# A change to a kernel

A Trainium2 kernel in raw Bass. Each change is traced through the code before it is run; then its result is given, and at the end why.

## The inputs

The reference program's inputs, by name, type and shape:

~~~text
x: float32 [1, 256, 256]
ctx_768: float32 [1, 4096, 192]
mask_1x1xSxS2_bk0: bool [1, 1, 256, 4096]
L0_xattn_ln_gamma: float32 [256]
L0_xattn_ln_beta: float32 [256]
L0_xattn_Wq: float32 [256, 1024]
L0_xattn_Wkv: float32 [192, 2048]
L0_xattn_Wo: float32 [1024, 256]
L0_xattn_bo: float32 [256]
L0_attn_Wqkv_w: float32 [768, 256]
L0_attn_Wqkv_b: float32 [768]
L0_attn_proj: float32 [24, 16]
L0_attn_out_w: float32 [256, 256]
L0_attn_out_b: float32 [256]
L0_ffn_w_q: float32 [2048, 256]
L0_ffn_keys: float32 [8, 64, 2, 128]
L0_ffn_expert_down: float32 [4096, 256]
L0_ffn_expert_up: float32 [4096, 256]
L0_ffn_norm_w: float32 [256]
L1_xattn_Wq: float32 [256, 256]
L1_xattn_bq: float32 [256]
L1_xattn_Wk: float32 [192, 256]
L1_xattn_bk: float32 [256]
L1_xattn_Wv: float32 [192, 256]
L1_xattn_bv: float32 [256]
L1_attn_wq: float32 [256, 256]
L1_attn_bq: float32 [256]
L1_attn_wk: float32 [256, 256]
L1_attn_bk: float32 [256]
L1_attn_wv: float32 [256, 256]
L1_attn_bv: float32 [256]
L1_attn_wo: float32 [256, 256]
L1_attn_bo: float32 [256]
L1_ffn_W_gate_router: float32 [256, 8]
L1_ffn_expert_bias: float32 [8]
L1_ffn_Wg: float32 [8, 256, 192]
L1_ffn_Wu: float32 [8, 256, 192]
L1_ffn_Wd: float32 [8, 192, 256]
L1_ffn_Wg_s: float32 [256, 192]
L1_ffn_Wu_s: float32 [256, 192]
L1_ffn_Wd_s: float32 [192, 256]
~~~

## The kernel

This version passes the check below. Parts that the changes do not touch are left out, as marked.

~~~python
from contextlib import ExitStack
import numpy as np
import concourse.bass as bass
from concourse import mybir
ACT = mybir.ActivationFunctionType
ALU = mybir.AluOpType
AX = mybir.AxisListType
F32 = mybir.dt.float32
BF16 = mybir.dt.bfloat16
U32 = mybir.dt.uint32
I32 = mybir.dt.int32
U8 = mybir.dt.uint8
P = 128
T = 256
TT = T // P
D = 256
DC = D // P
CD = 192
S2 = 4096
GRP = 64
GROUPS = S2 // GRP
BLK = 512
KT_PER = BLK // P
TILES = (4, 3)
OFFSET = (0, 4 * P)
TURN = sum(TILES) * P
# ... lines 27 to 35 left out
EH, NK = 8, 64
GS = 16
HALF = P // GS // 2
# ... lines 39 to 51 left out
class Chain:
    def __init__(self, eng, sem):
        self.eng, self.sem, self.n = eng, sem, 0
    def __call__(self, ins):
        self.n += 1
        ins.then_inc(self.sem, 1)
        self.eng.wait_ge(self.sem, self.n)
def build(nc, a, out):
    with ExitStack() as ctx:
        def sb(name, shape, dt=F32):
            return ctx.enter_context(nc.sbuf_tensor(name, shape, dt))
        def sem(name):
            return ctx.enter_context(nc.semaphore(name))
        banks = ctx.enter_context(nc.psum_tensor("bank", [P, 8, 512], F32))
        bank = [banks[:, i, :] for i in range(8)]
# ... lines 67 to 94 left out
        prob = region_g[:, 2048:4096].rearrange("p (b e k) -> p b e k", b=2, e=2)
        mask_w = region_g[:, 5952:8192].rearrange("p (t w) -> p t w", t=TT)
        oT = region_g[:, 2048:4096].rearrange("p (c n) -> p c n", c=8)
        wo = sb("wo", [P, 8, D])
        qT = sb("qT", [P, 8, T])
        qT_flat = qT[:, :, :].rearrange("p m q -> p (m q)")
        region_u = sb("region_u", [P, 8192])
        alpha = region_u[:, 5248:7296].rearrange("p (m t e d) -> p m t e d", m=XP, t=TT, e=2)
        l_T = region_u[:, 7296:7552]
        l_rep = region_u[:, 7552:7808].rearrange("p (t g k) -> p t g k", t=TT, g=4)
        pick_pair = region_u[:, 7808:8064].rearrange("p (j n) -> p j n", j=2)
        region_d = sb("region_d", [P, 8192])
        probT = region_d[:, 4096:8192].rearrange("p (b e k q) -> p b e k q", b=2, e=2, k=KT_PER)
        wqk2 = region_u[:, 0:2048].rearrange("p (c n) -> p c n", c=DC)
        wv2 = region_u[:, 2048:2560].rearrange("p (c n) -> p c n", c=DC)
        wo2 = region_u[:, 2560:3072].rearrange("p (c n) -> p c n", c=DC)
        proj = region_u[:, 3072:3200]
        minus_half = region_u[:, 3200:3328]
        band = region_u[:, 3328:3840].rearrange("p (t k) -> p t k", t=TT)
        mixT = region_u[:, 3840:4224]
        def part(region, at, size):
            return region[:, at:at + size]
        q2T = part(region_a, 0, 1024).rearrange("p (c n) -> p c n", c=4)
        k2T = part(region_a, 1024, 1024).rearrange("p (c n) -> p c n", c=4)
        q2sq = part(region_a, 2048, 1024).rearrange("p (c n) -> p c n", c=4)
        k2sq = part(region_a, 3072, 1024).rearrange("p (c n) -> p c n", c=4)
        fq = part(region_a, 4096, 1024).rearrange("p (t h m) -> p t h m", t=TT, h=LH)
        fk = part(region_a, 5120, 1024).rearrange("p (t h m) -> p t h m", t=TT, h=LH)
        fqT = part(region_a, 6144, 1024).rearrange("p (c n) -> p c n", c=4)
        fkT = part(region_a, 7168, 1024).rearrange("p (c n) -> p c n", c=4)
        p2 = part(region_a, 8192, 4096).rearrange("p (b g t k) -> p b g t k", b=2, g=4, t=TT)
        p2T = [part(region_a, at, 2048).rearrange("p (g k) -> p g k", g=4) for at in (12288, 2048)]
        mixed = part(region_g, 0, 3072).rearrange("p (b g n) -> p b g n", b=2, g=4)
        v2 = part(region_g, 3072, TT * LH * 32).rearrange("p (t h d) -> p t h d", t=TT, h=LH)
        lin = part(region_g, 4672, TT * D).rearrange("p (t h d) -> p t h d", t=TT, h=LH)
        pvhT = part(region_g, 5184, 2048).rearrange("p (c w n) -> p c w n", c=4, w=2)
# ... lines 131 to 137 stand in the diff
        w_sim = sb("w_sim", [P, DC, 2 * EH * NK])
        hidden = region_g[:, :].rearrange("p (h t) -> p h t", h=ET)
        hidden_sh = region_g[:, :].rearrange("p (h t s n) -> p t s h n", h=ET, t=TT, s=2)
        w_sim_flat = w_sim[:, :, :].rearrange("p c n -> p (c n)")
        hot_lo = [part(region, at, GS * P // 2).bitcast(BF16).rearrange("p (l s) -> p l s", s=GS)
                  for region, at in ((region_a, 0), (region_a, 1024), (w_sim_flat, 0))]
        hot_hi = [part(region, at, 3 * GS * ET // 2).bitcast(BF16).rearrange("p (w h s) -> p w h s", w=3, s=GS)
                  for region, at in ((region_a, 2048), (region_a, 2816), (w_sim_flat, 1024))]
        hit_hi = [part(region_a, at, GS * ET // 2).bitcast(BF16).rearrange("p (h s) -> p h s", s=GS)
                  for at in (4096, 4352, 4608)]
        iota_h = part(region_a, 6400, GS * P // 2).bitcast(BF16).rearrange("p (l s) -> p l s", s=GS)
        chosen_h = part(region_a, 7424, 5 * P // 2).bitcast(BF16).rearrange("p (k n) -> p k n", k=5)
        rest_w = part(region_a, 7744, P)
        iota = part(region_a, 5120, P)
        chosenT = part(region_a, 5248, 3 * P).rearrange("p (s n) -> p s n", s=3)
        top = part(region_a, 5632, TT * 2 * EH * 8).rearrange("p (t g k) -> p t g k", t=TT, g=2 * EH)
        top_i = part(region_a, 5888, TT * 2 * EH * 8).bitcast(U32).rearrange("p (t g k) -> p t g k", t=TT, g=2 * EH)
        top_h = part(region_a, 6144, TT * EH * 8).bitcast(BF16).rearrange("p (t g k) -> p t g k", t=TT, g=2 * EH)
        iota_8 = part(region_a, 7872, 4).bitcast(BF16)
        pairs = part(region_a, 0, TT * EH * 64).rearrange("p (t h k) -> p t h k", t=TT, h=EH)
        pick = part(region_a, 1024, 512).bitcast(BF16).rearrange("p (k j) -> p k j", j=8)
        best = part(region_a, 2048, P).rearrange("p (t k) -> p t k", t=TT)
        best_i = part(region_a, 2176, P).bitcast(U32).rearrange("p (t k) -> p t k", t=TT)
        rank_i = part(region_a, 2304, 2 * P).bitcast(U32).rearrange("p (s t k) -> p s t k", s=2, t=TT)
        rank = part(region_a, 2560, P).bitcast(BF16).rearrange("p (s n) -> p s n", s=2)
        side = part(region_a, 2816, 2 * P).rearrange("p (s t k) -> p s t k", s=2, t=TT)
        expert = part(region_a, 3072, P).rearrange("p (t k) -> p t k", t=TT)
        expert_i = part(region_a, 3200, P).bitcast(U32).rearrange("p (t k) -> p t k", t=TT)
        split_i = part(region_a, 3328, 2 * P).bitcast(U32).rearrange("p (s t k) -> p s t k", s=2, t=TT)
        chosen = part(region_a, 3584, 6 * P).rearrange("p (s t c n) -> p s t c n", s=3, t=TT, c=2)
        wq4 = part(qT_flat, 0, 512).rearrange("p (c n) -> p c n", c=DC)
        wk4T = part(qT_flat, 512, 2 * (CD + 1)).rearrange("p (c n) -> p c n", c=DC)
        wv4a = part(qT_flat, 898, D)
        wv4b = part(qT_flat, 1154, D)[0:CD - P + 1]
        ctxT_a = region_d[:, 0:S2]
        ctxT_b = region_d[:, S2:2 * S2]
# ... lines 174 to 205 left out
        wg6 = part(region_u, 0, DC * FALL).rearrange("p (c n) -> p c n", c=DC)
        wu6 = part(region_u, DC * FALL, DC * FALL).rearrange("p (c n) -> p c n", c=DC)
# ... lines 208 to 239 left out
        x_in, ident_in, columns_in, weights_in, mask_in, small_in, wkv_in, wo_in = (
            sem(n) for n in ("x_in", "ident_in", "columns_in", "weights_in", "mask_in", "small_in", "wkv_in", "wo_in"))
        rows_in, bias_added = sem("rows_in"), sem("bias_added")
        ctx_landed = sem("ctx_landed")
        dve_step = sem("dve_step")
        consts_set = sem("consts_set")
        blocks_seen, blocks_counted, range_set = sem("blocks_seen"), sem("blocks_counted"), sem("range_set")
        xn_ready, xnT_psum, xnT_ready = sem("xn_ready"), sem("xnT_psum"), sem("xnT_ready")
        q_psum, q_ready = sem("q_psum"), sem("q_ready")
        bias_ready, kv_psum, k_ready, v_ready = (
            sem(n) for n in ("bias_ready", "kv_psum", "k_ready", "v_ready"))
        s_ready, nm_blk_ready, nm_ready, diff_ready, prob_ready, alpha_ready = (
            sem(n) for n in ("s_ready", "nm_blk_ready", "nm_ready", "diff_ready", "prob_ready", "alpha_ready"))
        pT_psum, pT_even, pT_odd, o_psum, o_scaled, o_added = (
            sem(n) for n in ("pT_psum", "pT_even", "pT_odd", "o_psum", "o_scaled", "o_added"))
        l_scaled, l_added, run_kept = sem("l_scaled"), sem("l_added"), sem("run_kept")
        l_ready, lT_psum, lT_ready, recip_psum, pick_in = (
            sem(n) for n in ("l_ready", "lT_psum", "lT_ready", "recip_psum", "pick_in"))
        oT_ready, y_psum, x_ready = sem("oT_ready"), sem("y_psum"), sem("x_ready")
        var_ready, root_ready = sem("var_ready"), sem("root_ready")
        stored = sem("stored")
        late_w_in, ctxT_in, ctx_rows_in, masks5_in, moe_in, moe_small_in = (
            sem(n) for n in ("late_w_in", "ctxT_in", "ctx_rows_in", "masks5_in", "moe_in", "moe_small_in"))
        q4_psum, q4_ready, qk4_psum, qk4_ready = (
            sem(n) for n in ("q4_psum", "q4_ready", "qk4_psum", "qk4_ready"))
        s4_psum, nm4_ready, diff4_ready, p4_ready, alpha4_ready, p4T_psum, p4T_ready0, p4T_ready1, o4_psum, o4_added = (
            sem(n) for n in ("s4_psum", "nm4_ready", "diff4_ready", "p4_ready", "alpha4_ready", "p4T_psum",
                             "p4T_ready0", "p4T_ready1", "o4_psum", "o4_added"))
        v5_ready = sem("v5_ready")
        reps_set, folded5_psum, folded5_ready, r5_ready, p5T_second = (
            sem(n) for n in ("reps_set", "folded5_psum", "folded5_ready", "r5_ready", "p5T_second"))
        o4_normed, o4T_psum, o4T_ready, ones4_set = (
            sem(n) for n in ("o4_normed", "o4T_psum", "o4T_ready", "ones4_set"))
        qkv5_psum, qkv5_ready, s5_psum, s5_ready, p5_ready, p5T_psum, p5T_ready, o5_psum = (
            sem(n) for n in ("qkv5_psum", "qkv5_ready", "s5_psum", "s5_ready", "p5_ready", "p5T_psum", "p5T_ready",
                             "o5_psum"))
        router_psum, router_exp, up6_psum, silu_ready, h6_ready, down6_psum, expert_added = (
            sem(n) for n in ("router_psum", "router_exp", "up6_psum", "silu_ready", "h6_ready",
                             "down6_psum", "expert_added"))
        up_in = sem("up_in")
        sim_in, experts_in, wsim_psum, wsim_ready, iota_in = (
            sem(n) for n in ("sim_in", "experts_in", "wsim_psum", "wsim_ready", "iota_in"))
        sim_psum, down_psum, gelu_ready, chosen_ready, chosenT_psum = (
            sem(n) for n in ("sim_psum", "down_psum", "gelu_ready", "chosen_ready", "chosenT_psum"))
        hit_ready, hot_ready, mixw_psum, hidden_ready = (
            sem(n) for n in ("hit_ready", "hot_ready", "mixw_psum", "hidden_ready"))
        lin_in, norm_done = sem("lin_in"), sem("norm_done")
        qk2_psum, q2_ready, k2_ready, v2_psum, v2_ready = (
            sem(n) for n in ("qk2_psum", "q2_ready", "k2_ready", "v2_psum", "v2_ready"))
        fq_psum, fk_psum, k_maxed, k_stab_ready, fq_arg, fk_arg, fq_ready, fk_ready = (
            sem(n) for n in ("fq_psum", "fk_psum", "k_maxed", "k_stab_ready", "fq_arg", "fk_arg", "fq_ready", "fk_ready"))
        pvhT_ready, turned_psum = sem("pvhT_ready"), sem("turned_psum")
        s2_psum, s2_ready, p2_ready, p2T_psum, p2T_even, p2T_odd, pv2_psum = (
            sem(n) for n in ("s2_psum", "s2_ready", "p2_ready", "p2T_psum", "p2T_even", "p2T_odd", "pv2_psum"))
        fT_psum, fqT_ready, fkT_ready, mix_psum, mix_ready, hv_psum = (
            sem(n) for n in ("fT_psum", "fqT_ready", "fkT_ready", "mix_psum", "mix_ready", "hv_psum"))
        gap_ready, gap_exp, att_ready, attT_psum, attT_ready = (
            sem(n) for n in ("gap_ready", "gap_exp", "att_ready", "attT_psum", "attT_ready"))
        norms = [0]
        def refine_rstd(dve, step):
            step(nc.vector.reciprocal(rstd[:, :], root[:, :]))
            step(nc.vector.scalar_tensor_tensor(newton[:, :], var[:, :], -0.5, rstd[:, :], ALU.mult, ALU.mult))
            step(nc.vector.tensor_tensor(newton[:, :], newton[:, :], rstd[:, :], ALU.mult))
            step(nc.vector.scalar_tensor_tensor(rstd[:, :], newton[:, :], 1.5, rstd[:, :], ALU.add, ALU.mult))
        def take_root(act, nth):
            act.wait_ge(var_ready, nth)
            nc.scalar.activation(root[:, :], var[:, :], ACT.Sqrt).then_inc(root_ready, 1)
        def layer_norm(dve, step, src, dst, after):
            for t in range(TT):
                ins = nc.vector.bn_stats(bn[:, t], src(t))
            step(ins)
            for t in range(TT):
                ins = nc.vector.bn_aggr(mv[:, t], bn[:, t])
            step(ins)
            nc.vector.tensor_scalar(var[:, :], mv[:, :, 1], *SCALE_AND_EPS[norms[0]], ALU.mult, ALU.add).then_inc(var_ready, 1)
            norms[0] += 1
            dve.wait_ge(root_ready, norms[0])
            refine_rstd(dve, step)
            for t in range(TT):
                ins = nc.vector.tensor_scalar(dst[:, t], src(t), mv[:, t, 0:1], rstd[:, t:t + 1],
                                              ALU.subtract, ALU.mult)
                ins.then_inc(after, 1)
        def within(b, last):
            return nc.s_assert_within(b, 0, last)
        def kept(t):
# ... lines 325 to 330 left out
        def turn_xn(pe, nth, into, spare=0, spare_bank=7):
            for k in range(spare):
                nc.tensor.transpose(bank[spare_bank][:, k % 4 * P:(k % 4 + 1) * P], ident[:, :], ident[:, :])
            for t in range(TT):
                pe.wait_ge(xn_ready, TT * (nth - 1) + t + 1)
                for c in range(DC):
                    mm = nc.tensor.transpose(into[c][:, t * P:(t + 1) * P],
                                             xn[:, t, c * P:(c + 1) * P], ident[:, :])
                    if t == TT - 1:
                        mm.then_inc(xnT_psum, 1)
        def turn_and_project(pe, nth, src, banks, w, into):
# ... lines 342 to 353 left out
            mm.then_inc(y_psum, 1)
# ... lines 355 to 362 left out
        def keep_second(banks):
            nc.vector.tensor_copy(x_res[:, 1], bank[banks[1]][:, 0:D]).then_inc(x_ready, 1)
        block = ctx.enter_context(nc.Block())
        @block.sync
        def _(sp):
            sp.dma_start(x_res[:, :, :], a["x"].rearrange("(t p) d -> p t d", p=P)).then_inc(x_in, 16)
            sp.dma_start(ident[:, :], a["ident"]).then_inc(ident_in, 16)
            sp.dma_start(mask_w.bitcast(U32)[:, :, 0:S2 // 4],
                         a["mask"].rearrange("(t p) w -> p t w", p=P)).then_inc(mask_in, 16)
            sp.dma_start(columns[:, :], a["columns"]).then_inc(columns_in, 16)
            sp.dma_start(wq, a["Wq"].rearrange("(c p) n -> p c n", p=P)).then_inc(weights_in, 16)
            sp.dma_start(blk_ends[:, :], a["block_ends"]).then_inc(small_in, 16)
            sp.dma_start(wkv[:, 0, :], a["Wkv"][0:P]).then_inc(wkv_in, 16)
            for k in range(2):
                own, cols = slice(64 * k, 64 * k + 64), slice(1024 * k, 1024 * k + 1024)
                sp.dma_start(wkv[own, 1, cols], a["Wkv"][P:CD, cols]).then_inc(wkv_in, 16)
            sp.wait_ge(range_set, 1)
            first = sp.value_load(rng_i[0:1, 0:1], min_val=0, max_val=GROUPS - 1)
            def load_block(at, stage):
                size = TILES[stage] * P
                sp.dma_start(ctx_a[:, 0:size], a["ctxT"][0:P, bass.ds(at, size)]).then_inc(ctx_landed, 16)
                for k in range(2):
                    sp.dma_start(ctx_b[64 * k:64 * k + 64, 0:size], a["ctxT"][P:CD, bass.ds(at, size)]
                                 ).then_inc(ctx_landed, 16)
            load_block(within(first * GRP, S2 - GRP), 0)
            n_turns = sp.value_load(rng_i[0:1, 1:2], min_val=1, max_val=NTURN)
            sp.dma_start(pick_pair, a["pick_pair"].rearrange("p (j n) -> p j n", j=2)).then_inc(pick_in, 16)
            sp.dma_start(rows[:, :], a["rows"].partition_broadcast(P)).then_inc(rows_in, 16)
            with sp.Fori(0, n_turns) as i:
                sp.wait_ge(kv_psum, i * (2 * XP) + XP)
                load_block(within(first * GRP + i * TURN + OFFSET[1], S2 + PAD - BLK), 1)
                sp.wait_ge(kv_psum, i * (2 * XP) + 2 * XP)
                load_block(within(first * GRP + (i + 1) * TURN, S2 + PAD - BLK), 0)
            sp.dma_start(wo[:, :, :], a["Wo"].rearrange("(c p) n -> p c n", p=P)).then_inc(wo_in, 16)
            for dst, name in ((wqk2, "wqk2"), (wv2, "wv2"), (wo2, "wo2")):
                sp.dma_start(dst, a[name].rearrange("(c p) n -> p c n", p=P)).then_inc(lin_in, 16)
# ... lines 399 to 410 stand in the diff
                             ).then_inc(up_in, 16)
            sp.dma_start(wq4, a["wq4"].rearrange("(c p) n -> p c n", p=P)).then_inc(late_w_in, 16)
            sp.dma_start(wk4T, a["wk4T"].rearrange("(c p) n -> p c n", p=P)).then_inc(late_w_in, 16)
            sp.dma_start(wv4a, a["wv4"][0:P]).then_inc(late_w_in, 16)
            sp.dma_start(wv4b, a["wv4"][P:CD + 1]).then_inc(late_w_in, 16)
            sp.dma_start(ctx_rows, a["ctx"].rearrange("(k p) d -> p k d", p=P)).then_inc(ctx_rows_in, 16)
            for w, name in enumerate(("wq5", "wk5", "wv5", "wo5")):
                sp.dma_start(w5[:, w], a[name].rearrange("(c p) n -> p c n", p=P)).then_inc(late_w_in, 16)
            sp.wait_ge(mixw_psum, 4 * HALF)
            sp.dma_start(ctxT_a, a["ctxT"][0:P, 0:S2]).then_inc(ctxT_in, 16)
            for k in range(2):
                sp.dma_start(ctxT_b[64 * k:64 * k + 64], a["ctxT"][P:CD, 0:S2]).then_inc(ctxT_in, 16)
            sp.wait_ge(x_ready, 5)
            sp.dma_start(keep5, a["keep5"].rearrange("p (t n) -> p t n", t=TT)).then_inc(masks5_in, 16)
            sp.dma_start(fill5, a["fill5"].rearrange("p (t n) -> p t n", t=TT)).then_inc(masks5_in, 16)
            sp.dma_start(wr6, a["wr6"].rearrange("(c p) n -> p c n", p=P)).then_inc(moe_small_in, 16)
            sp.dma_start(ebias6, a["ebias6"].partition_broadcast(P)).then_inc(moe_small_in, 16)
            sp.dma_start(iota6, a["iota"][:, 0:MOE]).then_inc(moe_small_in, 16)
            sp.dma_start(wg6, a["wg6"].rearrange("(c p) n -> p c n", p=P)).then_inc(moe_in, 16)
            sp.dma_start(wu6, a["wu6"].rearrange("(c p) n -> p c n", p=P)).then_inc(moe_in, 16)
            full = FALL // P
            sp.dma_start(wd6[:, 0:full], a["wd6"][0:full * P].rearrange("(m p) n -> p m n", p=P)).then_inc(moe_in, 16)
            sp.dma_start(wd6[0:FALL - full * P, full], a["wd6"][full * P:FALL]).then_inc(moe_in, 16)
            for t in range(TT):
                sp.wait_ge(x_ready, 10 + t)
                sp.dma_start(out.rearrange("(t p) d -> p t d", p=P)[:, t], x_res[:, t, :]).then_inc(stored, 16)
            sp.wait_ge(stored, 32)
        @block.tensor
        def _(pe):
            pe.wait_ge(ident_in, 16)
            pe.wait_ge(consts_set, 2)
            turn_xn(pe, 1, (bank[0], bank[1]))
            for k in range(14):
                nc.tensor.transpose(bank[3][:, k % 4 * P:(k % 4 + 1) * P], ident[:, :], ident[:, :])
            pe.wait_ge(blocks_seen, 1)
            for t in range(TT):
# ... lines 447 to 528 left out
                    keys_and_values(1, tiles)
                    for p in range(XP):
                        own_or_kept = tiles if p >= 2 else tiles_kept
                        scores(p, 0, tiles, base8, base32)
                        if p == XP - 1:
                            values(p - 2, own_or_kept, base8, base16)
                        if p >= 1:
                            turn(p - 1, 1, tiles, base16, base32)
                        if p < XP - 1:
                            values(p - 2, own_or_kept, base8, base16)
                        scores(p, 1, tiles, base8, base32)
                        turn(p, 0, tiles, base16, base32)
                        if p + 2 < XP:
                            keys_and_values(p + 2, tiles)
            values(-2, TILES[1], n_turns * 16, n_turns * 32)
            turn(-1, 1, TILES[1], n_turns * 32, n_turns * 64)
            pe.wait_ge(l_ready, 1)
            for t in range(TT):
                mm = nc.tensor.transpose(bank[0][:, t * P:(t + 1) * P], l_rep[:, t].rearrange("p g k -> p (g k)"),
                                         ident[:, :])
            mm.then_inc(lT_psum, 1)
            pe.wait_ge(k_ready, n_turns * (2 * XP))
            pe.wait_ge(v_ready, n_turns * (2 * XP))
            pe.wait_ge(pick_in, 16)
            pe.wait_ge(lT_ready, 1)
            for j in range(2):
                for g in range(4):
                    own = slice(32 * g, 32 * g + 32)
                    mm = nc.tensor.matmul(bank[g][:, j * T:(j + 1) * T], lhsT=pick_pair[own, j, :], rhs=l_T[own, :],
                                          start=True, stop=True)
            mm.then_inc(recip_psum, 1)
            values(-1, TILES[1], n_turns * 16, n_turns * 32)
            pe.wait_ge(wo_in, 16)
            for c in range(8):
                pe.wait_ge(oT_ready, c + 1)
                for t in range(TT):
# ... lines 565 to 582 stand in the diff
                                          lhsT=wqk2[:, c, m * P:(m + 1) * P], rhs=xnT[:, c, :],
                                          start=c == 0, stop=c == DC - 1)
                if m % 2:
                    mm.then_inc(qk2_psum, 1)
            for t in range(TT):
                dst = bank[0][:, t * D:(t + 1) * D]
                for c in range(DC):
                    mm = nc.tensor.matmul(dst, lhsT=xnT[:, c, t * P:(t + 1) * P], rhs=wv2[:, c, :],
                                          start=c == 0, stop=c == DC - 1)
            mm.then_inc(v2_psum, 1)
            def of_head(x, g, c, cols):
                return x[32 * g:32 * g + 32, c, cols]
            def scores2(c):
                if c == 1:
                    pe.wait_ge(s2_ready, 4)
                if c >= 2:
                    pe.wait_ge(mix_ready, 4 * (c - 1))
                for t in range(TT):
                    for g in range(4):
                        mm = nc.tensor.matmul(bank[4 + g][:, t * T:(t + 1) * T],
                                              lhsT=of_head(q2T, g, c, slice(t * P, (t + 1) * P)),
                                              rhs=of_head(k2T, g, c, slice(0, T)), start=True, stop=True)
                        if t == TT - 1:
                            mm.then_inc(s2_psum, 1)
            pe.wait_ge(q2_ready, 4)
            pe.wait_ge(k2_ready, 4)
            scores2(0)
            for x2, sq, ready, psum, first in ((q2T, q2sq, q2_ready, fq_psum, 2), (k2T, k2sq, k2_ready, fk_psum, 0)):
                pe.wait_ge(ready, 5)
                if x2 is k2T:
                    pe.wait_ge(v2_ready, 1)
                for t in range(TT):
                    for c in range(4):
                        dst = bank[first + t][:, c * P:(c + 1) * P]
                        nc.tensor.matmul(dst, lhsT=x2[:, c, t * P:(t + 1) * P], rhs=proj, start=True, stop=False)
                        mm = nc.tensor.matmul(dst, lhsT=sq[:, c, t * P:(t + 1) * P], rhs=minus_half,
# ... lines 619 to 676 left out
                mm.then_inc(turned_psum, 1)
            pe.wait_ge(fq_ready, 2)
            turn_features(fq, 2)
            scores2(1)
            pe.wait_ge(fk_arg, 2)
            turn2(0, 0)
            turn2(0, 1)
            pe.wait_ge(fk_ready, 2)
            pe.wait_ge(fqT_ready, 2)
            turn_features(fk, 2)
            turn2(0, 2)
            pe.wait_ge(fkT_ready, 2)
            products(0)
            turn2(0, 3)
            for c in range(2):
                scores2(c + 2)
                values2(c)
                mixed_values(c)
                turn2(c + 1, 0)
                turn2(c + 1, 1)
                products(c + 1)
                turn2(c + 1, 2)
                turn2(c + 1, 3)
            turn2(3, 0)
            products(3)
            values2(2)
            mixed_values(2)
            for g in range(1, 4):
                turn2(3, g)
            pe.wait_ge(mix_ready, 16)
            for c in range(3):
                turn_back(c)
            values2(3)
            mixed_values(3)
            turn_back(3)
            for k in range(10):
# ... lines 713 to 721 stand in the diff
                        mm = nc.tensor.matmul(bank[2 + 2 * t + half][:, :], lhsT=xnT[:, c, t * P:(t + 1) * P],
                                              rhs=w_sim[:, c, half * 512:(half + 1) * 512],
                                              start=c == 0, stop=c == DC - 1)
                    mm.then_inc(sim_psum, 1)
            pe.wait_ge(experts_in, 32)
            for e in range(ET):
                b = e // 2
                if e % 2 == 0 and b >= 4:
                    pe.wait_ge(gelu_ready, b - 3)
                for c in range(DC):
                    mm = nc.tensor.matmul(bank[(6, 7, 0, 1)[b % 4]][:, (e % 2) * T:(e % 2 + 1) * T],
                                          lhsT=downT[:, c, e * P:(e + 1) * P], rhs=xnT[:, c, :],
                                          start=c == 0, stop=c == DC - 1)
                if e % 2:
                    mm.then_inc(down_psum, 1)
                if e == ET - 7:
                    pe.wait_ge(chosen_ready, 3)
                    for k in range(3):
                        for t in range(TT):
                            mm = nc.tensor.transpose(bank[2 + t][:, k * P:(k + 1) * P],
                                                     chosen[:, k, t].rearrange("p c n -> p (c n)"), ident[:, :])
                    mm.then_inc(chosenT_psum, 1)
            pe.wait_ge(gelu_ready, ET // 2 - 2)
            add_residual((6, 7))
            def mix_weights(n):
                pe.wait_ge(hot_ready, n + 1)
                if n == 2:
                    pe.wait_ge(gelu_ready, ET // 2)
                if n >= 3:
                    pe.wait_ge(hidden_ready, n - 2)
                for s in range(GS):
                    for w in range(3):
                        for k in range(2):
                            own = slice(64 * k, 64 * k + 64)
                            mm = nc.tensor.matmul(
                                bank[MIXED[n % 3] + k][:, :].rearrange("p (h s) -> p h s", h=ET)[:, :, s],
# ... lines 758 to 776 left out
            mm.then_inc(y_psum, 1)
# ... lines 778 to 784 left out
            turn_xn(pe, 4, (bank[0], bank[1]))
# ... lines 786 to 876 left out
            mm.then_inc(y_psum, 1)
# ... lines 878 to 887 left out
            turn_xn(pe, 5, (bank[0], bank[1]), spare=4)
# ... lines 889 to 930 left out
            turn_xn(pe, 6, (bank[0], bank[1]), spare=26)
# ... lines 932 to 940 left out
            def gate_and_up(n):
# ... lines 942 to 945 left out
                for w, at in ((wg6, 0), (wu6, T)):
                    for c in range(DC):
                        mm = nc.tensor.matmul(bank[b][0:size, at:at + T], lhsT=w[:, c, m * P:m * P + size],
# ... lines 949 to 966 left out
            def down_shared():
                pe.wait_ge(h6_ready, FT)
                pe.wait_ge(expert_added, 3)
                for t in range(TT):
                    nc.tensor.matmul(bank[ACCS[0][t]][:, 0:D], lhsT=h6[:, MOE, t * P:(t + 1) * P], rhs=wd6[:, MOE, :],
                                     start=True, stop=False)
                    nc.tensor.matmul(bank[ACCS[0][t]][:, 0:D], lhsT=h6[0:REM, FT - 1, t * P:(t + 1) * P],
                                     rhs=wd6[0:REM, FT - 1, :], start=False, stop=True).then_inc(y_psum, 1)
# ... lines 975 to 980 left out
        def _(act):
# ... lines 982 to 1000 left out
                act.wait_ge(kv_psum, base8 + (p + 1))
                nc.scalar.copy(keys[:, p, 0:tiles * P], bank[2 * slot_of("kv", p)][:, 0:tiles * P]).then_inc(k_ready, 1)
            def exps(p, t, tiles, base16, base32):
                u, s = 2 * p + t, slot_of(p, t)
                act.wait_ge(nm_ready, base16 + (u + 1))
                if u >= 2:
                    act.wait_ge(pT_psum, base32 + 2 * u)
                for e in range(2):
                    nc.scalar.activation(prob[:, u % 2, e, 0:tiles * P], bank[2 * s + e][:, 0:tiles * P], ACT.Exp,
                                         scale=-1.0, bias=nm_new[:, p, t, e:e + 1],
                                         accum_out=l_blk[:, p, t, e:e + 1]).then_inc(prob_ready, 1)
                act.wait_ge(diff_ready, base16 + (u + 1))
                nc.scalar.activation(alpha[:, p, t], m_diff[:, p, t, :].unsqueeze(2).to_broadcast([P, 2, XD]), ACT.Exp
                                     ).then_inc(alpha_ready, 1)
            with act.Fori(0, n_turns) as i:
                for stage in range(2):
                    tiles = TILES[stage]
                    base8 = act.snap(i * 16 + 8 * stage)
                    base16 = act.snap(i * 32 + 16 * stage)
                    base32 = act.snap(i * 64 + 32 * stage)
                    copy_keys(0, tiles, base8)
                    for e in range(2):
                        turned_half(-1, 1, e, TILES[1 - stage], base32)
                    copy_keys(1, tiles, base8)
                    for p in range(XP):
                        if p == XP - 1:
                            exps(p, 0, tiles, base16, base32)
                        if p >= 1:
                            for e in range(2):
                                turned_half(p - 1, 1, e, tiles, base32)
                        if p < XP - 1:
                            exps(p, 0, tiles, base16, base32)
                        exps(p, 1, tiles, base16, base32)
                        turned_half(p, 0, 0, tiles, base32)
                        if p + 2 < XP:
                            copy_keys(p + 2, tiles, base8)
# ... lines 1037 to 1046 stand in the diff
                act.wait_ge(qk2_psum, 3 + m // 2)
                ins = nc.scalar.activation(k2T[:, m, :], bank[4 + m // 2][:, (m % 2) * T:(m % 2 + 1) * T], ACT.Identity,
                                           bias=qk_bias[:, 4 + m:5 + m], scale=0.5).then_inc(k2_ready, 1)
            act.wait_ge(k2_ready, 4)
            nc.scalar.activation(k2sq, k2T, ACT.Square).then_inc(k2_ready, 1)
            def exp_features(arg, ready, f):
                for t in range(TT):
                    act.wait_ge(arg, t + 1)
                    nc.scalar.activation(f[:, t, :, 0:LM], f[:, t, :, 0:LM], ACT.Exp).then_inc(ready, 1)
            def copy_features(nth, first, fT, ready):
                for k in range(2):
                    act.wait_ge(fT_psum, nth + k)
                    nc.scalar.activation(fT[:, 2 * k:2 * k + 2, :],
                                         bank[first + k][:, :].rearrange("p (c n) -> p c n", c=2),
                                         ACT.Identity, bias=qk_bias[:, 8:9]).then_inc(ready, 1)
            def exps2(c, g):
                h = 4 * c + g
                act.wait_ge(s2_ready, h + 1)
                for t in range(TT):
                    own = p2[:, c % 2, g, t, :]
                    ins = nc.scalar.activation(own, own, ACT.Exp, scale=-1.0, bias=nm2[:, t, h:h + 1],
                                               accum_out=sum2[:, t, h:h + 1])
                ins.then_inc(p2_ready, 1)
            def copy_p2T(c, g):
                act.wait_ge(p2T_psum, 4 * c + g + 1)
                if c >= 2 and g == 0:
                    act.wait_ge(pv2_psum, c - 1)
                nc.scalar.copy(p2T[c % 2][:, g, :], bank[0][:, :]).then_inc(p2T_even, 1)
            def copy_values(c):
                act.wait_ge(hv_psum, c + 1)
                nc.scalar.copy(pvhT[:, c], bank[2 + c % 2][:, :].rearrange("p (w n) -> p w n", w=2)
                               ).then_inc(pvhT_ready, 1)
            for g in range(4):
                exps2(0, g)
            exp_features(fq_arg, fq_ready, fq)
            copy_features(1, 2, fqT, fqT_ready)
            exp_features(fk_arg, fk_ready, fk)
            copy_p2T(0, 0)
            copy_features(3, 2, fkT, fkT_ready)
            copy_p2T(0, 2)
            for g in range(4):
                exps2(1, g)
            for c in (1, 2):
                copy_p2T(c, 0)
                exps2(c + 1, 0)
                copy_values(c - 1)
                exps2(c + 1, 1)
                copy_p2T(c, 2)
                exps2(c + 1, 2)
                exps2(c + 1, 3)
            copy_p2T(3, 0)
            copy_values(2)
            copy_p2T(3, 2)
            act.wait_ge(gap_ready, 1)
            nc.scalar.activation(stat[:, 1], stat[:, 0], ACT.Exp, scale=-1.0).then_inc(gap_exp, 1)
            copy_values(3)
# ... lines 1103 to 1108 stand in the diff
                                 ).then_inc(xnT_ready, 1)
            for b in range(ET // 2):
                act.wait_ge(down_psum, b + 1)
                nc.scalar.activation(hidden[:, 2 * b:2 * b + 2, :],
                                     bank[(6, 7, 0, 1)[b % 4]][:, :].rearrange("p (e t) -> p e t", e=2), ACT.Gelu
                                     ).then_inc(gelu_ready, 1)
            take_root(act, 4)
            act.wait_ge(folded5_psum, 1)
            nc.scalar.copy(wvo5[:, :, :], bank[2][:, :].rearrange("p (c n) -> p c n", c=DC)).then_inc(folded5_ready, 1)
            keep_first(act, 4, (6, 7))
            act.wait_ge(xnT_psum, 7)
            nc.scalar.copy(xnT[:, 0, :], bank[0][:, 0:T]).then_inc(xnT_ready, 1)
            act.wait_ge(folded5_psum, 2)
            nc.scalar.copy(wqk5[:, :, :], bank[3][:, :].rearrange("p (c n) -> p c n", c=DC)).then_inc(folded5_ready, 1)
            act.wait_ge(qk4_psum, 1)
            nc.scalar.copy(qk_a, bank[3][:, 0:T]).then_inc(qk4_ready, 1)
            def exps4(u):
                t = u % TT
                act.wait_ge(nm4_ready, u + 1)
                if u >= 2:
                    act.wait_ge(p4T_psum, 2 * (u - 1))
                for half in range(2):
                    nc.scalar.activation(p4[:, u % 2, half * 512:(half + 1) * 512], bank[2 * (u % 2) + half][:, :],
                                         ACT.Exp, bias=shift4[:, t:t + 1], accum_out=sum4[:, u, half:half + 1]
                                         ).then_inc(p4_ready, 1)
                act.wait_ge(diff4_ready, u + 1)
                nc.scalar.activation(alpha4[:, u:u + 1], diff4[:, u:u + 1], ACT.Exp).then_inc(alpha4_ready, 1)
            def copy_p4T(u):
                act.wait_ge(p4T_psum, 2 * u + 1)
                if u >= 2:
                    act.wait_ge(o4_psum, u - 1)
                nc.scalar.copy(p4T[:, u % 2, 0:512], bank[4][:, :]).then_inc(p4T_ready0, 1)
            for t in range(TT):
                exps4(t)
                copy_p4T(t)
            for i in range(1, UNITS // TT):
# ... lines 1145 to 1176 left out
        def _(dve):
# ... lines 1178 to 1194 left out
            def find_range():
                dve.wait_ge(small_in, 16)
                dve.wait_ge(blocks_counted, 1)
                def at(k, size):
                    return rng[:, k:k + size]
                counted, ends, more = at(0, GROUPS), at(GROUPS, 2 * GROUPS), at(3 * GROUPS, NTURN)
                both, begin, minus_span, n, last = (at(3 * GROUPS + NTURN + k, size) for k, size in
# ... lines 1202 to 1265 left out
            with dve.Fori(0, n_turns) as i:
                for stage in range(2):
# ... lines 1268 to 1271 left out
                    at = within(first * GRP + i * TURN + OFFSET[stage], (S2 - BLK, S2)[stage])
                    nc.vector.tensor_scalar(bias_h[:, :, 0:tiles * P], mask_b[:, :, bass.ds(at, tiles * P)], -1.0, -MASKED,
# ... lines 1274 to 1312 left out
            dve.wait_ge(y_psum, 1)
# ... lines 1314 to 1433 left out
            dve.wait_ge(y_psum, 2)
# ... lines 1435 to 1442 left out
            for t in range(TT):
                for half in range(2):
                    dve.wait_ge(sim_psum, 2 * t + half + 1)
                    sims = [bank[2 + 2 * t + half][:, k * NK:(k + 1) * NK] for k in range(EH)]
                    for k in range(EH):
                        ins = nc.vector.max(top[:, t, half * EH + k, :], sims[k])
                    step(ins)
                    for k in range(EH):
                        ins = nc.vector.max_index(top_i[:, t, half * EH + k, :], top[:, t, half * EH + k, :], sims[k])
# ... lines 1452 to 1454 left out
            for t in range(TT):
                ins = nc.vector.tensor_tensor(pairs[:, t].rearrange("p h (a b) -> p h a b", a=8),
                                              sided[:, t, :, 0, :].unsqueeze(3).to_broadcast([P, EH, 8, 8]),
                                              sided[:, t, :, 1, :].unsqueeze(2).to_broadcast([P, EH, 8, 8]), ALU.add)
            step(ins)
            for t in range(TT):
                for h in range(EH):
                    ins = nc.vector.max(best[:, t, h * 8:(h + 1) * 8], pairs[:, t, h, :])
            step(ins)
            for t in range(TT):
                for h in range(EH):
# ... lines 1466 to 1473 left out
            for k in range(2):
# ... lines 1475 to 1478 left out
                step(nc.vector.tensor_tensor(picked, picked, keys.unsqueeze(2).to_broadcast([P, TT * EH, 8, 8]),
                                             ALU.mult))
                step(nc.vector.tensor_reduce(side[:, k].rearrange("p t k -> p (t k)"), pick, AX.X, ALU.add))
            step(nc.vector.scalar_tensor_tensor(expert, side[:, 0], float(NK), side[:, 1], ALU.mult, ALU.add))
# ... lines 1483 to 1509 left out
            def weigh(n):
                dve.wait_ge(mixw_psum, 2 * n + 2)
                b = MIXED[n % 3]
                t, at = n // HALF, n % HALF * GS
                own = hidden_sh[:, t, :, :, at:at + GS]
# ... lines 1515 to 1527 left out
            dve.wait_ge(y_psum, 3)
# ... lines 1529 to 1596 left out
            dve.wait_ge(y_psum, 4)
# ... lines 1598 to 1684 left out
            for t in range(TT):
                dve.wait_ge(y_psum, 5 + t)
# ... lines 1687 to 1701 left out
def laid_out(i):
# ... lines 1703 to 1715 left out
    a = {
# ... lines 1717 to 1725 left out
        "w_q": f["L0_ffn_w_q"], "keysT": np.ascontiguousarray(f["L0_ffn_keys"].transpose(3, 0, 2, 1).reshape(P, -1)),
# ... lines 1727 to 1759 left out
~~~

## The check

Each version is built for the chip and then run in the instruction-level simulator with its race detector on. The run must end, and the outputs must be finite and agree with the reference within bounds. A version can fail by a data race, a semaphore race, a deadlock, NaN or inf, wrong values, a read of memory that it has not written, or a refusal by the build. The simulator fills memory that was never written with NaN and refuses most reads of bytes that still belong to an earlier tile.

## Change 1, to the kernel above

~~~diff
--- before.py
+++ after.py
@@ -131,7 +131,8 @@
         att = part(region_g, 4160, TT * D).rearrange("p (t h d) -> p t h d", t=TT, h=LH)
         att_flat = part(region_g, 4160, TT * D).rearrange("p (t n) -> p t n", t=TT)
         attT = sb("attT", [P, DC, T])
-        w_q3 = part(region_d, 0, 4096).rearrange("p (g d) -> p g d", g=2 * EH)
+        w_q3 = [part(region, at, 2 * EH * P).rearrange("p (g d) -> p g d", g=2 * EH)
+                for region, at in ((region_d, 0), (region_u, 5248))]
         keysT = part(region_u, 4224, 1024)
         downT = region_d[:, :].rearrange("p (c e) -> p c e", c=DC)
         up = region_u[:, :].rearrange("p (h d) -> p h d", h=ET)
@@ -399,12 +400,15 @@
             for dst, name in ((proj, "proj"), (minus_half, "minus_half"), (mixT, "mixT"), (qk_bias[:, :], "qk_bias")):
                 sp.dma_start(dst, a[name]).then_inc(lin_in, 16)
             sp.dma_start(band, a["band"].rearrange("p (t k) -> p t k", t=TT)).then_inc(lin_in, 16)
-            sp.dma_start(w_q3, a["w_q"].rearrange("(g p) d -> p g d", p=P)).then_inc(sim_in, 16)
+            sp.dma_start(w_q3[0], a["w_q"].rearrange("(g p) d -> p g d", p=P)[:, :, 0:P]).then_inc(sim_in, 16)
             sp.dma_start(keysT, a["keysT"]).then_inc(sim_in, 16)
-            sp.wait_ge(wsim_psum, 4)
+            sp.wait_ge(y_psum, 1)
+            sp.dma_start(w_q3[1], a["w_q"].rearrange("(g p) d -> p g d", p=P)[:, :, P:D]).then_inc(sim_in, 16)
+            sp.wait_ge(wsim_psum, 2)
             for c in range(DC):
                 sp.dma_start(downT[:, c], a["downT"][c * P:(c + 1) * P]).then_inc(experts_in, 16)
             sp.wait_ge(x_ready, 3)
+            sp.wait_ge(wsim_psum, 4)
             sp.dma_start(iota, a["iota"]).then_inc(iota_in, 16)
             for c in range(2):
                 sp.dma_start(up[:, c * 16:(c + 1) * 16], a["up"].rearrange("(h l) d -> l h d", l=P)[:, c * 16:(c + 1) * 16]
@@ -565,18 +569,19 @@
                     mm = nc.tensor.matmul(bank[4 + t][:, 0:D], lhsT=oT[:, c, t * P:(t + 1) * P], rhs=wo[:, c, :],
                                           start=c == 0, stop=c == 7)
             mm.then_inc(y_psum, 1)
-            pe.wait_ge(sim_in, 32)
-            for c in range(DC):
+            def key_weights(c):
                 for g in range(2 * EH):
                     mm = nc.tensor.matmul(bank[(3, 2, 6, 7)[2 * c + g // EH]][:, (g % EH) * NK:(g % EH + 1) * NK],
-                                          lhsT=w_q3[:, g, c * P:(c + 1) * P], rhs=keysT[:, g * NK:(g + 1) * NK],
+                                          lhsT=w_q3[c][:, g, :], rhs=keysT[:, g * NK:(g + 1) * NK],
                                           start=True, stop=True)
                     if g % EH == EH - 1:
                         mm.then_inc(wsim_psum, 1)
-            turn_xn(pe, 2, (bank[0], bank[1]))
+            pe.wait_ge(sim_in, 32)
+            key_weights(0)
+            turn_xn(pe, 2, (bank[0], bank[1]), spare=4)
             pe.wait_ge(lin_in, 128)
             pe.wait_ge(xnT_ready, 4)
-            pe.wait_ge(wsim_ready, 4)
+            pe.wait_ge(wsim_ready, 2)
             for m in range(8):
                 for c in range(DC):
                     mm = nc.tensor.matmul(bank[2 + m // 2][:, (m % 2) * T:(m % 2 + 1) * T],
@@ -713,9 +718,12 @@
                 nc.tensor.transpose(bank[2][:, k % 4 * P:(k % 4 + 1) * P], ident[:, :], ident[:, :])
             pe.wait_ge(bias_added, 2)
             turn_and_project(pe, 1, att_flat, (0, 1), wo2, (2, 3))
-            turn_xn(pe, 3, (bank[0], bank[1]), spare=26)
+            pe.wait_ge(sim_in, 48)
+            key_weights(1)
+            turn_xn(pe, 3, (bank[0], bank[1]), spare=4, spare_bank=5)
             pe.wait_ge(xnT_ready, 6)
             pe.wait_ge(x_ready, 3)
+            pe.wait_ge(wsim_ready, 4)
             for t in range(TT):
                 for half in range(2):
                     for c in range(DC):
@@ -1037,10 +1045,12 @@
             for e in range(2):
                 turned_half(-1, 1, e, TILES[1], n_turns * 64)
             take_root(act, 2)
-            for k in range(4):
+            def copy_key_weights(k):
                 act.wait_ge(wsim_psum, k + 1)
                 nc.scalar.copy(w_sim[:, k // 2, (k % 2) * 512:(k % 2 + 1) * 512], bank[(3, 2, 6, 7)[k]][:, :]
                                ).then_inc(wsim_ready, 1)
+            copy_key_weights(0)
+            copy_key_weights(1)
             act.wait_ge(xnT_psum, 3)
             nc.scalar.copy(xnT[:, 0, :], bank[0][:, 0:T]).then_inc(xnT_ready, 1)
             for m in range(4):
@@ -1103,6 +1113,8 @@
             act.wait_ge(attT_psum, 1)
             nc.scalar.copy(attT[:, 0, :], bank[0][:, 0:T]).then_inc(attT_ready, 1)
             take_root(act, 3)
+            copy_key_weights(2)
+            copy_key_weights(3)
             keep_first(act, 3, (2, 3))
             act.wait_ge(xnT_psum, 5)
             nc.scalar.activation(xnT[:, 0, :], bank[0][:, 0:T], ACT.Copy, scale=column("L0_ffn_norm_w", 0)
~~~

### Trace

1. The hunks in diff order.
 - Views: `w_q3` becomes two views of 2 * 8 * 128 = 2048 fp32 columns, region_d 0:2048 and region_u 5248:7296. It was one view, region_d 0:4096.
 - SP: `w_q3[0]` and `keysT` go out on `sim_in`. Then come `wait_ge(y_psum, 1)`, `w_q3[1]` on `sim_in`, and `wait_ge(wsim_psum, 2)` before downT. A `wait_ge(wsim_psum, 4)` is added before iota and up.
 - PE, first place: `key_weights(c)` is defined and `key_weights(0)` runs after `sim_in` 32, into banks 3 and 2. `turn_xn(pe, 2, ...)` gains four spare transposes into bank 7. The `wsim_ready` wait drops from 4 to 2.
 - PE, second place: a wait for `sim_in` 48, then `key_weights(1)` into banks 6 and 7. Spares fall from 26 in bank 7 to 4 in bank 5. A `wsim_ready` 4 wait is added.
 - ACT: copies 0 and 1 stay. Copies 2 and 3 move to after `take_root(act, 3)`.

2. Shapes and sources. For c=0 the DMA takes `[:, :, 0:P]` of a [128, 16, 256] arrangement into [128, 16, 128]. For c=1 it takes `P:D`, the same shape. `w_q3[c][:, g, :]` is [128, 128], and `keysT[:, g*NK:(g+1)*NK]` is [128, 64] out of 1024 = 16 * 64 columns. The old lhsT columns were `c * P:(c + 1) * P`, so the halves match. Each DMA run is 512 bytes and contiguous. Values and legality agree.

3. Does `w_q3[1]` overwrite something live at region_u 5248:7296? That range is exactly `alpha`, while `l_T` begins at 7296 and keysT ends at 4224 + 1024 = 5248. The linear attention inputs end with mixT at 4224. The printed ACT write of alpha is in the turn loop. Its rescaling consumers are in unprinted lines, but the normalised `oT` is waited through `pe.wait_ge(oT_ready, c + 1)` up to 8 before the matmuls whose last one increments `y_psum`. SP's `wait_ge(y_psum, 1)` stands after that chain. No conflict shows in the printed lines.

4. Is the early downT load safe? downT covers region_d 0:8192. Its c=0 half replaces w_q3[0], and its c=1 half replaces probT at 4096:8192. `wsim_psum` 2 comes from the last matmul of `key_weights(0)` (g=15). The Trainium skill's TensorE page states that matmuls complete in program order, so that increment also follows the last `values(-1, ...)` reads of probT. w_q3[1] is not in region_d. This closes.

5. Are up and iota safe? `up` covers all of region_u, including keysT and w_q3[1], both read by `key_weights(1)`. The new `sp.wait_ge(wsim_psum, 4)` follows its g=15 matmul and precedes both up DMAs. This closes.

6. PSUM at the first place. key_weights(0): g=0..7 writes bank 3, g=8..15 bank 2, so `wsim_psum` goes 1, 2. ACT copies both and gives `wsim_ready` 2. PE waits for 2 before m=0 writes bank 2. The four spares write bank 7 at columns 0, 128, 256 and 384. The old code wrote the same bank at the same point with key weights, and the next listed use is PE's own scores2(0), so no ACT or DVE reader is between. The readers of the softmax phase precede the oT chain of step 3.

7. PSUM at the second place. Before turn_back, banks 6 and 7 hold scores2(3) or its products, and `pe.wait_ge(mix_ready, 16)` precedes turn_back. Some lines around products are left out. key_weights(1) gives `wsim_psum` 3 and 4. ACT's k=2 and k=3 copies read banks 6 and 7 into `w_sim[:, 1]`. The bank 5 spares and key_weights(1) follow the same `mix_ready` 16 and also the `att_ready` 1 wait in `turn_and_project`, which DVE raises after its reads of what turn_back wrote in banks 4 to 7. `wait_ge(wsim_ready, 4)` precedes both the similarity matmuls, which read w_sim, and the down matmuls in banks 6 and 7. This likely closes.

8. Can these waits form a cycle? SP needs `y_psum` 1, which needs `wo_in` and oT, whose DMAs SP issued earlier. PE then needs `sim_in` 32, whose first two DMAs were issued before SP's wait. At the second place PE needs 48, and the third DMA needs only `y_psum` 1. ACT takes root 3 after the projection, then waits `wsim_psum` 3, which PE reaches without the xn of norm 3, because key_weights(1) precedes turn_xn 3. SP's `wsim_psum` 4 comes after `x_ready` 3, and neither needs iota or up. No cycle is seen.

9. Which increments can meet PE's `wait_ge(sim_in, 32)`? Before the change two DMAs fed `sim_in`, 16 + 16 = 32, so 32 was the whole total. Now three feed it, for a total of 48. The question is whether the third is held until PE has passed the 32 wait.
 The PE order is: the last Wo matmul, `mm.then_inc(y_psum, 1)`, then `pe.wait_ge(sim_in, 32)`. SP's order is: issue w_q3[0], issue keysT, `sp.wait_ge(y_psum, 1)`, issue w_q3[1]. SP is released by an increment that stands before the PE wait, not after it. SP has no wait on `sim_in` of its own, so it does not know that the first two have landed.

10. Numbers for one schedule. w_q3[0] has delivered 16 and keysT 12 when `y_psum` becomes 1. SP issues w_q3[1], and four of its engine completions arrive: 16 + 12 + 4 = 32. PE passes and reads a keysT that is partly unwritten.

11. Does the SP queue close this? The Trainium skill's DMA page says that completion is not FIFO per issuing engine and that HWDGE spreads a DMA over up to 16 engines that finish independently. It warns that two DMAs in flight on one semaphore let a wait pass through the later one's early completions. All three destinations have 128 partitions, so k is 16. One shared issuing queue therefore does not order them.

12. Could another wait have made the first two complete before `y_psum` 1? `pe.wait_ge(wo_in, 16)` concerns wo, issued earlier, and says nothing of `sim_in`. The oT chain does not use keysT or w_q3. The `lin_in` 128 wait comes later on PE and is another semaphore. Nothing printed orders them. The other new wait, `sim_in` 48, equals the total of three and is sound.

13. Weighing. Memory reuse, banks, shapes and the wait graph hold on the printed lines. The remaining fault is the partial wait at 32, with the third DMA's increments unordered against it. The missing order is there on every schedule, though wrong data needs a late keysT or w_q3[0]. A detector that checks which increments can meet a wait should flag it ahead of any data symptom. The underlying data race on keysT is the second possibility. A pass remains possible if the detector treats one queue's completions as ordered. The forecast is a semaphore race on `sim_in`.

Verdict before the run: it fails with a semaphore race (chance of passing: 24 in 100).

### Result

The version failed with a semaphore race.

~~~text
SemaphoreRace: SP (I-156) increments semaphore 197:sim_in from 32 to 48 and is not ordered after PE (I-1371)'s wait for it >= 32, which can be met by SP (I-153) (incremented it to 16), SP (I-154) (incremented it to 32) and also by SP (I-154) (incremented it to 32) and this update: on hardware the wait may pass after either.
~~~

## Trying a fix

Steps 9 to 11 found this fault. I-153 and I-154 load `w_q3[0]` and `keysT`, for 16 and 32; the update to 48 is the `w_q3[1]` load, and I-1371 is `pe.wait_ge(sim_in, 32)`. SP must see 32 itself before it issues that third load.

~~~diff
--- before.py
+++ after.py
@@ -404,4 +404,5 @@
             sp.dma_start(keysT, a["keysT"]).then_inc(sim_in, 16)
             sp.wait_ge(y_psum, 1)
+            sp.wait_ge(sim_in, 32)
             sp.dma_start(w_q3[1], a["w_q"].rearrange("(g p) d -> p g d", p=P)[:, :, P:D]).then_inc(sim_in, 16)
             sp.wait_ge(wsim_psum, 2)
~~~

The third load now follows all 32 counts that PE's wait needs, so none of its completions can fill that wait. The new SP wait depends only on two loads issued before it, so it closes no cycle. PE's wait for 48 is the full total. The remaining risk is a data race hidden by the first report, likely over `alpha` or another view of region_u in left-out lines; the printed chain to `y_psum` 1 speaks against it. Chance of passing: 88 in 100.

The patched version passed the check.

The pass confirms that the added wait clears the race and that no second fault that the check can see hid behind it; no chip ran it. It cures the fault and keeps the split, giving up the overlap of `w_q3[1]` with a late `w_q3[0]` or `keysT`. The cause's "SP must see 32 itself" is too strong: moving `sp.wait_ge(wsim_psum, 2)` above the third load would also order it. The forecast's `alpha` remark rested on left-out lines.

## Why change 1 failed

For a wait for at least a count, a further increment is safe when it is ordered after the wait or after the increments which that wait counted. The completion rule behind this is on the Trainium skill's DMA page: several engines finish one DMA independently, so only the full count shows that its data has landed. Before the change, 32 was the whole total of `sim_in`, so no other increment could fill the wait. On a chip, `key_weights(0)` could read stale operands when the loads run late (not run).

The trace in hindsight. The forecast was right. Step 9 decided it with SP's release, and the sum of step 10 and the rule of step 11 hold. Steps 3, 6 and 7 rest partly on left-out lines: the `alpha` consumers, the softmax bank readers and the `products` lines. The patched version keeps those buffer and bank placements, so its pass settles those doubts for the simulator, along with the cycle question of step 8; the chip is not run. Step 9 names one order that would do, the third load after PE's wait. The patch supplies the other, the third load after the two counted ones, which also removes the underlying race on `keysT` that step 13 names.

To carry over. When a change adds an increment to a semaphore that has an intermediate wait, as a later piece of a split DMA does here, check that the added increment is ordered after that wait or after all the increments which the wait counts. A release signalled before the wait does not by itself show either, and neither does a shared issuing queue.
